# A change to a kernel

A Trainium2 kernel in raw Bass. Each change is traced through the code before it is run; then its result is given, and at the end why.

## The inputs

From the reference program:

~~~python
kernel_name = 'mk_audio_tower_d1_tok_audfeat768_r4_405c2b'
~~~

The reference program's inputs, by name, type and shape:

~~~text
x: float32 [4, 1024, 192]
L0_tok_w_dw: float32 [192, 1, 7]
L0_tok_b_dw: float32 [192]
L0_tok_w_pw: float32 [192, 192, 1]
L0_tok_b_pw: float32 [192]
L0_tok_gamma: float32 [192]
L0_tok_beta: float32 [192]
L0_attn_Wq: float32 [192, 192]
L0_attn_Wk: float32 [192, 192]
L0_attn_Wv: float32 [192, 192]
L0_attn_Wo: float32 [192, 192]
L0_ffn_Wg: float32 [192, 8]
L0_ffn_bg: float32 [8]
L0_ffn_W1: float32 [8, 192, 768]
L0_ffn_b1: float32 [8, 768]
L0_ffn_W2: float32 [8, 768, 192]
L0_ffn_b2: float32 [8, 192]
L0_ffn_Wv: float32 [192]
L0_ffn_bv: float32 []
L0_ffn_Wm: float32 [192]
L0_ffn_bm: float32 []
L0_ffn_Wo: float32 [2, 192]
L0_ffn_bo: float32 [192]
L0_ffn_bk_scale: float32 []
~~~

## The kernel

This version passes the check below. Parts that the changes do not touch are left out, as marked.

~~~python
from contextlib import ExitStack
import concourse.bass as bass
from concourse import mybir
P = 128
F32 = mybir.dt.float32
I32 = mybir.dt.int32
BF16 = mybir.dt.bfloat16
ALU = mybir.AluOpType
ACT = mybir.ActivationFunctionType
AX = mybir.AxisListType.X
B, S, D = 4, 1024, 192
DC = D // 2
TAPS = 7
HALO = TAPS // 2
N = S // 2
NT = N // P
TT = B * NT
# ... lines 18 to 23 left out
HG = HEADS // 4
HR = HD + 1
HC4 = 4 * HR
PARTS = 3
# ... lines 28 to 35 left out
FIRST_QUAD = 2 * PAIRS
E, HID = 8, 768
# ... lines 38 to 43 stand in the diff
GR = 4
SL = LCH // GR
LEVELS = CH.bit_length() - 1
GROUP_SCALE = 2.0 ** -7
ROW = D + 2
# ... lines 49 to 53 left out
class Steps:
    def __init__(self, eng, sem):
        self.eng, self.sem, self.count = eng, sem, 0
    def mark(self, ins):
        ins.then_inc(self.sem, 1)
        self.count += 1
        return ins
    def settle(self, but=0):
        self.eng.wait_ge(self.sem, self.count - but)
    def then(self, ins):
        self.mark(ins)
        self.settle()
# ... lines 66 to 68 left out
def build(nc, t):
    with ExitStack() as ctx:
        def sb(name, shape, dt=F32):
            return ctx.enter_context(nc.sbuf_tensor(name, shape, dt))
        def sem(name):
            return ctx.enter_context(nc.semaphore(name))
        ring = [ctx.enter_context(nc.psum_tensor(f"ring{i}", [P, 2, 512], F32)) for i in range(2)]
        att_all = ctx.enter_context(nc.psum_tensor("att", [P, HG, 512], F32))
        att = [att_all[:, i, :] for i in range(HG)]
        misc = ctx.enter_context(nc.psum_tensor("misc", [P, 512], F32))
        def squares(u):
# ... lines 80 to 86 stand in the diff
        wpw = sb("wpw", [DC, 2, D])
        dft_c = sb("dft_c", [DC, 2, D])
# ... lines 89 to 94 left out
        ident = sb("ident", [P, P])
        tri_strict = sb("tri_strict", [P, P])
# ... lines 97 to 100 left out
        ones = sb("ones", [P, P])
        rev = sb("rev", [P, E])
        thr = sb("thr", [P, TT])
        tidx = sb("tidx", [1, SLOT_TILES + 1])
# ... lines 105 to 125 left out
        wvrow = sb("wvrow", [P, D])
# ... lines 127 to 129 left out
        wide = sb("wide", [P, 2 * S])
# ... lines 131 to 156 left out
        x2_all = sb("x2_all", [P, TT, ROW])
# ... lines 158 to 162 left out
        lg = sb("lg", [P, TT, E + 1])
        score = sb("score", [P, TT])
        mx = sb("mx", [P, TT])
        ex = sb("ex", [P, TT, E])
        oh = sb("oh", [P, TT, E])
        key = sb("key", [P, TT, E])
# ... lines 169 to 178 stand in the diff
        score_t = sb("score_t", [TT, P])
        token_row = sb("token_row", [P, TT])
# ... lines 181 to 189 left out
        meta = sb("meta", [P, SLOT_TILES, 2])
# ... lines 191 to 193 left out
        junk = y[:].rearrange("p a b -> p (a b)")[:, 0:N]
# ... lines 195 to 198 left out
        neg_pos = sb("neg_pos", [P, 2])
        qq = sb("qq", [P, SL + 2, GR, 2, 2])
# ... lines 201 to 212 left out
        mask_l = sb("mask_l", [B * CH, LCH])
# ... lines 214 to 226 left out
        def dram(name, shape, dt=F32):
            return nc.dram_tensor(name, shape, dt, kind="Internal").ap()
        part_dram = [dram(f"{n}_parts", (PARTS, HD, HEADS, N), BF16) for n in "qk"]
        xs_dram = dram("tokens_by_expert", (SLOT_TILES * P, ROW))
        ffn_dram = dram("ffn_by_token", (B * N + SLOT_TILES * P, D + 1))
        v_lanes = ffn_dram[0:B * N, D:D + 1].rearrange("(c l) one -> c (l one)", l=LCH)
        sc_dram = dram("scores_linear", (B * N,))
# ... lines 234 to 237 left out
        s_wm = sem("moe_weights_loaded")
        s_out = sem("output_stored")
        zeroed, idle_zeroed = sem("buffers_zeroed"), sem("idle_operand_zeroed")
        conv_done = sem("conv_done")
        taps_ready, tap_sums_done, tap_sums_copied = sem("taps_ready"), sem("tap_sums_done"), sem("tap_sums_copied")
        pw_done = sem("pointwise_done")
# ... lines 244 to 253 left out
        s_part_out = [sem("q_parts_stored"), sem("k_parts_stored")]
# ... lines 255 to 271 left out
        x2_ready = sem("x2_ready")
        dve_step, pool_step, act_step = sem("dve_step"), sem("pool_step"), sem("act_step")
        ones_rows = sem("bias_rows_ready")
        t2_done, t2_copied = sem("x2_transposed"), sem("x2T_copied")
        lg_done = sem("logits_done")
        nd_ready, ex_ready, sc_ready = sem("logits_shifted"), sem("exp_ready"), sem("score_ready")
        oh_ready, cnt_done = sem("one_hot_ready"), sem("counts_done")
        pos_ready, te_ready = sem("positions_ready"), sem("tile_experts_ready")
        s_fill, s_scatter = sem("slots_filled"), [sem("first_tokens_scattered"), sem("last_tokens_scattered")]
        mask_ready, mt_done, mt_copied = sem("mask_ready"), sem("mask_transposed"), sem("mask_t_copied")
        s_mask = sem("mask_in_lanes")
        st_done, st_copied = sem("scores_transposed"), sem("score_t_copied")
        s_sc_out, s_sc_in = sem("scores_stored"), sem("scores_spread")
        s_w1a, s_w1b, s_w2 = sem("w1a_loaded"), sem("w1b_loaded"), sem("w2_loaded")
# ... lines 286 to 292 stand in the diff
        s_ys = [sem(f"expert_out_stored{i}") for i in range(2)]
        s_ffn = [sem(f"ffn_loaded{b}") for b in range(B)]
# ... lines 295 to 303 left out
        CONV = [(wdw, "w_dw"), (vec2, "vec2"), (ident, "ident")]
        FRONT = [(wpw, "w_pw"), (dft_c, "dft_c"), (cos_n, "cos_n"), (sin_n, "sin_n")]
        ATTN = [(gamma, "gamma"), (beta, "beta"), (wq, "wq"), (wk, "wk"), (wv, "wv"),
                (wo, "wo"), (pick, "pick"), (sel, "sel"), (pref, "pref"), (steps, "steps"), (ones, "ones")]
        MOE = [(tri_strict, "tri_strict"), (rev, "rev"), (thr, "thr"), (tidx, "tidx"), (wgm, "wgm"),
               (wvrow, "wvrow"), (bvcol, "bvcol"), (onecol, "onecol"), (scale3, "scale3"), (token_row, "token_row"),
               (b1t, "b1t")]
# ... lines 311 to 317 stand in the diff
            front(0)
            project(0)
# ... lines 320 to 329 left out
        def _(sp):
            def load(dst, name, s):
                sp.dma_start(dst if isinstance(dst, bass.AP) else dst[:], t[name]).then_inc(s, 16)
            def load_x(b):
                if b > 0:
                    sp.wait_ge(tap_sums_done, 1 if b == 1 else 3)
                    sp.wait_ge(conv_done, 2 * b)
# ... lines 337 to 346 left out
            def project(b):
# ... lines 348 to 357 left out
                sp.wait_ge(s_part_out[0], 16 * 2 * PARTS * (b + 1))
# ... lines 359 to 369 left out
                sp.wait_ge(s_part_out[1], 16 * 2 * PARTS * (b + 1))
# ... lines 371 to 374 left out
            sp.dma_start(xs_dram, t["empty_rows"]).then_inc(s_fill, 16)
            for dst, name in MOE:
                load(dst, name, s_wm)
            sp.dma_start(w1a[:], t["w1a"]).then_inc(s_w1a, 16)
            order(front, project, attend)
            sp.wait_ge(row_done, B)
            sp.wait_ge(conv_done, 2 * B)
            sp.wait_ge(s_stack, 16 * STACK_LOADS * B)
            sp.dma_start(w2[:], t["w2"]).then_inc(s_w2, 16)
            sp.wait_ge(s_done, NU * B)
            sp.dma_start(w1b, t["w1b"]).then_inc(s_w1b, 16)
            sp.wait_ge(wo_done, B)
# ... lines 387 to 417 stand in the diff
            sp.wait_ge(t2_done, B)
            for b in range(B):
                sp.dma_start(x2_all[:, NT * b:NT * b + NT, 0:D],
# ... lines 421 to 428 left out
        def _(pool):
# ... lines 430 to 438 left out
            def project(b):
                pass
            def attend(b):
                for n in range(NU):
                    pool.wait_ge(sq_done, NU * b + n + 1)
                    diag = squares(n)[:, :, 0:P]
                    nc.gpsimd.affine_select(diag, diag, [[0, len(UNITS[n][1])], [1, P]], ALU.is_ge, minus_one,
# ... lines 446 to 456 stand in the diff
                nc.gpsimd.indirect_dma_start(ffn_dram, bass.IndirectOffsetOnAxis(target[slot][:], 0),
                                             ys[slot], None).then_inc(s_ys[slot], 16)
            for i in range(SLOT_TILES):
                store_slots(i, i % 2)
        @block.scalar
        def _(act):
            def front(b):
                for i in range(NF):
# ... lines 465 to 469 left out
                    if i == 1:
                        nc.scalar.activation(gh[0:1, 0, D:D + NC], ring[0][0:1, i, 2 * P:2 * P + NC], ACT.Copy
                                             ).then_inc(gh_copied, 1)
                    nc.scalar.activation(gh[:, i, 0:D], ring[0][:, i, 0:D], ACT.Copy).then_inc(gh_copied, 1)
                act.wait_ge(row_done, b + 1)
                if b > 0:
                    act.wait_ge(xn_ready, b)
# ... lines 477 to 484 stand in the diff
                    j, heads = UNITS[n]
# ... lines 486 to 489 left out
                        act.wait_ge(av_done, NU * b + n - 3)
# ... lines 491 to 496 stand in the diff
                    if g == 0 and b > 0:
                        act.wait_ge(tok_done, 2 * b)
                    nc.scalar.activation(oT[:, g, :], att[g], ACT.Copy).then_inc(ot_copied, 1)
            def turned_back(b):
                act.wait_ge(back_done, b + 1)
                nc.scalar.activation(att_T, ring[0][0:DC, :, :], ACT.Copy).then_inc(back_copied, 1)
            def project(b):
# ... lines 504 to 509 left out
                nc.scalar.activation(xnT[0:DC, :, :], ring[0][0:DC, :, :], ACT.Copy).then_inc(xt_copied, 1)
                if b > 0:
                    sums(b - 1)
                for s, part, ready1, ready2, rest_ready, r, out in (
# ... lines 514 to 516 left out
                    if b > 0:
                        act.wait_ge(out, 16 * 2 * PARTS * b)
                    nc.scalar.activation(part[0][:], ring[r][0:DC, :, :], ACT.Copy).then_inc(ready1, 1)
                    act.wait_ge(rest_ready, b + 1)
                    nc.scalar.activation(part[1][:], rest, ACT.Copy).then_inc(ready2, 1)
# ... lines 522 to 539 left out
            def copy_taps(n, half):
                act.wait_ge(tap_sums_done, n + 1)
# ... lines 542 to 547 stand in the diff
                    act.wait_ge(k3_ready, B)
                if b >= 2:
                    act.wait_ge(lg_done, b - 1)
                nc.scalar.activation((xnT, x2T)[b % 2][0:DC, :, :], turn_bank(b)[0:DC, :, :],
# ... lines 552 to 563 stand in the diff
                nc.scalar.activation(xsT[slot][:], att[slot][:, 0:2 * P].rearrange("p (c n) -> p c n", c=2),
                                     ACT.Copy).then_inc(xst_copied, 1)
            def gelu(i, slot):
# ... lines 567 to 569 left out
                for c in range(HC):
                    nc.scalar.activation(hT[slot][:, c, :], ring[slot][:, c % 2, P * (c // 2):P * (c // 2) + P],
                                         ACT.Gelu_apprx_tanh, bias=b1_col[slot][:, c:c + 1]
                                         ).then_inc(gelu_done, 1)
            def pair(i, last=False):
                gelu(2 * i + 1, 1)
                copy_slots(2 * i + 2, 0)
                gelu(2 * i + 2, 0)
# ... lines 578 to 585 stand in the diff
            pair(LAST_PAIR, last=True)
        @block.vector
        def _(dve):
            st = Steps(dve, dve_step)
            def convolve(b, halves=(0, 1)):
# ... lines 591 to 593 left out
                if b > 0:
                    dve.wait_ge(pw_done, 2 * b)
                for half in halves:
                    chunks = 1 if b == 1 or (b == 0 and half == 1) else 2
                    for tap in range(TAPS):
                        for c in range(chunks):
# ... lines 600 to 605 left out
                            else:
                                st.settle(but=chunks - 1)
                                ins = nc.vector.scalar_tensor_tensor(dst, src, w, dst, ALU.mult, ALU.add)
                            st.mark(ins)
                    st.settle()
                    nc.vector.tensor_scalar(nz[:, 0:1], nz[:, 0:1], 1.0, None, ALU.mult).then_inc(conv_done, 1)
# ... lines 612 to 629 left out
            def pool(b):
                for half in range(2):
                    dve.wait_ge(pw_done, 2 * b + half + 1)
# ... lines 633 to 637 left out
                    for o in range(2):
                        st.settle(but=1 - o)
                        part = outer_inner(pooled[:, o, 0:N], half)
# ... lines 641 to 648 left out
                    nc.vector.tensor_tensor(odd[:, :, QT * half + skip:QT * half + QT], near[:, :, skip:],
                                            far[:, :, skip:], ALU.subtract).then_inc(pool_done, 1)
# ... lines 651 to 681 left out
            def project(b):
                for src, part, ready1, rest_ready, ready2, ready3 in (
# ... lines 684 to 690 left out
                    nc.vector.tensor_tensor(part[2][:], rest, part[1][:], ALU.subtract).then_inc(ready3, 1)
                    dve.wait_ge(ready3, b + 1)
                if b > 0:
                    divide(b - 1)
                    if b < B - 1:
                        convolve(b + 1, (1,))
                    add_attended(b - 1)
# ... lines 698 to 704 stand in the diff
            def divide(b):
                for a in range(2):
                    dve.wait_ge(tok_done, 2 * b + a + 1)
                    st.then(nc.vector.reciprocal(rden[:, a, :], by_token[:, a, :, HD]))
                    nc.vector.tensor_tensor(attended[:, a, :, :], by_token[:, a, :, 0:HD],
                                            rden[:, a, :, None].to_broadcast([P, 2 * HEADS, HD]), ALU.mult
                                            ).then_inc(o_ready, 1)
            def add_attended(b):
                dve.wait_ge(wo_done, b + 1)
# ... lines 714 to 719 stand in the diff
            nc.vector.memset(gh[:, 0, D:D + NC], 0.0).then_inc(gh_zeroed, 1)
# ... lines 721 to 723 left out
            nc.vector.tensor_tensor(taps, ident[0:DC, None, 0:DC].to_broadcast([DC, TAPS, DC]),
                                    wdw[:, 1, :, None].to_broadcast([DC, TAPS, DC]), ALU.mult
                                    ).then_inc(taps_ready, 1)
            dve.wait_ge(zeroed, 1)
# ... lines 728 to 779 stand in the diff
                V.tensor_copy(w1_wide[slot], w1a[:, bass.ds(e * HID, HID)]).then_inc(w1_fetched, 1)
# ... lines 781 to 813 stand in the diff
                dve.wait_ge(dn_done, i + 1)
                out = ys[slot][:, 0:D]
                V.tensor_tensor(out, att[2][:, 0:D], b2[:, bass.ds(e * D, D)], ALU.add
                                ).then_inc(ys_copied, 1)
                dve.wait_ge(ys_copied, i + 1)
                V.tensor_scalar(out, out, meta[:, bass.ds(i, 1), 0], None, ALU.mult
# ... lines 820 to 837 stand in the diff
            st.mark(V.tensor_scalar(v2[0:half, :], lanes[0:half, :], bvcol[0:half, 0:1], -V_MAX, ALU.add, ALU.max))
            st.then(V.tensor_scalar(v2[half:P, :], lanes[half:P, ::-1], bvcol[half:P, 0:1], -V_MAX,
                                    ALU.add, ALU.max))
            by_group = v2[:].rearrange("p (g l) -> p g l", g=GR)
            st.mark(V.tensor_scalar(vv[:, :, :, 0], by_group, V_MAX, -1.0, ALU.min, ALU.mult))
# ... lines 843 to 868 left out
            V.tensor_scalar(lm[0][:], whole, size[:, 3:4], None, ALU.mult).then_inc(lm_ready, 1)
# ... lines 870 to 879 left out
            dve.wait_ge(s_mask, 16)
# ... lines 881 to 935 left out
            V.tensor_scalar(f_rows, misc[:, 0:P], onecol[:, 0:1], None, ALU.add).then_inc(rows_copied, 1)
            for b in range(B):
                dve.wait_ge(ft_done, b + 1)
                for i in range(2):
                    hb = h_all[:, NT * b + 2 * i:NT * b + 2 * i + 2, :]
                    V.tensor_tensor(hb, hb, sums_of[2 * b + i][:, 0:2 * D].rearrange("p (t d) -> p t d", d=D),
                                    ALU.add).then_inc(out_ready, 1)
        @block.tensor
        def _(pe):
            def keep_clock(n, bank=att[2]):
                for _ in range(n):
                    nc.tensor.matmul(bank[:, 0:2 * P], idle[:, 0:P], idle[:], start=True, stop=True)
            def pointwise(b):
# ... lines 949 to 954 left out
                for half in range(2):
# ... lines 956 to 960 left out
                    pe.wait_ge(conv_done, 2 * b + half + 1)
# ... lines 962 to 966 left out
                    last.then_inc(pw_done, 1)
# ... lines 968 to 1058 left out
            def attend(b):
# ... lines 1060 to 1076 left out
                def values(n):
                    j, heads = UNITS[n]
                    pe.wait_ge(p_ready, NU * b + n + 1)
                    for at, h in enumerate(heads):
                        g, q = divmod(h, 4)
                        last = nc.tensor.matmul(att[g][QUAD * q:QUAD * q + QUAD, P * j:N],
                                                va[:, j, h, :], squares(n)[:, at, :],
                                                start=(j == 0), stop=(j == NT - 1))
# ... lines 1085 to 1090 stand in the diff
                            values(n - 2)
                    else:
# ... lines 1093 to 1095 left out
            def turn(b):
                pe.wait_ge(x2_ready, b + 1)
                if b >= 2:
                    pe.wait_ge(t2_copied, b - 1)
                for c in range(2):
                    for i in range(NT):
# ... lines 1102 to 1107 stand in the diff
                    for c in range(2):
                        last = nc.tensor.matmul(misc[:, at:at + E + 1],
                                                (xnT, x2T)[b % 2][0:DC + c, c, P * i:P * i + P],
                                                wgm[0:DC + c, c, :], start=(c == 0), stop=(c == 1))
                last.then_inc(lg_done, 1)
# ... lines 1113 to 1140 left out
            for b in range(1, B):
                if b + 1 < B:
                    pointwise(b + 1)
                    transform(b + 1)
# ... lines 1145 to 1178 stand in the diff
                nc.tensor.transpose(att[slot][:, 0:P], xs[slot][:, 0:P], ident[:])
                nc.tensor.transpose(att[slot][:, P:2 * P], xs[slot][:, P:2 * P], ident[:]).then_inc(xst_done, 1)
            def up(i, slot):
                pe.wait_ge(w1_fetched, 3 * i + 2)
                pe.wait_ge(xst_copied, i + 1)
                ahead(pe, gelu_done, HC * (i - 1))
                out = [ring[slot][:, c % 2, P * (c // 2):P * (c // 2) + P] for c in range(HC)]
                for c in range(HC):
                    nc.tensor.matmul(out[c], w1_wide[slot][:, P * c:P * c + P], xsT[slot][:, 0, :],
                                     start=(c < 2), stop=False)
                for c in range(HC):
                    rows = slice((D - P) * (c % 2), (D - P) * (c % 2 + 1))
                    last = nc.tensor.matmul(out[c], w1_pair[slot][rows, P * (c // 2):P * (c // 2) + P],
                                            xsT[slot][rows, 1, :], start=False, stop=(c >= HC - 2))
                last.then_inc(up_done, 1)
            def down(i, slot):
                e = pe.value_load(te_i[0:1, bass.ds(i, 1)], min_val=0, max_val=E - 1)
                ahead(pe, ys_copied, i)
                for c in range(HC):
                    if c % 2 == 0:
                        pe.wait_ge(gelu_done, HC * i + c + 2)
                    last = nc.tensor.matmul(att[2][:, 0:D], hT[slot][:, c, :],
                                            w2[:, bass.ds((e * HC + c) * D, D)],
# ... lines 1202 to 1208 stand in the diff
                turn_slots(2 * i + 2, 0, i + 2)
                down(2 * i, 0)
                up(2 * i + 2, 0)
# ... lines 1212 to 1229 stand in the diff
            nc.tensor.matmul(misc[:, 256:256 + LCH], both_ways, v_raw[0:B * CH, :], start=True, stop=True
                             ).then_inc(lanes_turned, 1)
            for i in range(LEVELS):
                at = (att[0], misc)[i % 2][:, 16 * i:16 * i + 16]
                nc.tensor.matmul(at, ident[:], unit[i], start=True, stop=False)
# ... lines 1235 to 1260 left out
def layouts(inp, np):
# ... lines 1262 to 1306 left out
    turned = 2 * B * CH - 1 - m
# ... lines 1308 to 1348 left out
~~~

## The check

Each version is built for the chip and then run in the instruction-level simulator with its race detector on. The run must end, and the outputs must be finite and agree with the reference within bounds. A version can fail by a data race, a semaphore race, a deadlock, NaN or inf, wrong values, a read of memory that it has not written, or a refusal by the build. The simulator fills memory that was never written with NaN and refuses most reads of bytes that still belong to an earlier tile. The race detector takes semaphore waits and drains, with what follows from them, as order. Queue order serves between TensorE's matmuls and transposes, except in the row-tile case below; on another engine it does not order a compute instruction's write after an earlier compute instruction's read, whatever the distance. It also counts as data races, when nothing orders them, two engines on one PSUM bank and 32-partition quadrant, reads included; two matmuls from different row tiles of one tiling mode into one bank and quadrant; and two Pool instructions in which different Q7 cores both read or both write the same 16 partitions, the cores being counted from each operand's start partition. A wait on an engine's compute instruction covers its earlier compute instructions. Most reads of SBUF or PSUM bytes last written under another tensor's name are refused, padding included.

## Change 1, to the kernel above

~~~diff
--- before.py
+++ after.py
@@ -38,6 +38,9 @@
 HC = HID // P
 UPS = HC // 2
 SLOT_TILES = TT + E - 1
+EARLY = TT - NT
+SURE = -(-(EARLY * P - E * (P - 1)) // P)
+PASSES = (slice(0, EARLY), slice(EARLY, TT))
 KEEP = int(N * (1.0 - 0.6))
 LCH = 32
 CH = N // LCH
@@ -80,7 +83,7 @@
             j, heads = UNITS[u]
             return (prob if len(heads) == 2 else prob4)[:, u % 4, :, 0:N - P * j]
         def turn_bank(b):
-            return ring[b % 2 if b < 2 else 3 - b]
+            return ring[b % 2]
         ring4 = [r[:, :, :].rearrange("p a (b n) -> p (a b) n", b=2) for r in ring]
         wdw = sb("wdw", [DC, 2, TAPS])
         vec2 = sb("vec2", [DC, 2, 2])
@@ -169,10 +172,10 @@
         cnt = sb("cnt", [P, E, TT])
         incl = sb("incl", [P, E, TT])
         excl = sb("excl", [P, E, TT])
-        et = sb("et", [P, 6, E])
+        et = sb("et", [P, 18, E])
         pos = sb("pos", [P, TT])
         pos_i = sb("pos_i", [P, TT], I32)
-        te = sb("te", [1, SLOT_TILES + 1])
+        te = sb("te", [1, 5, SLOT_TILES + 1])
         te_i = sb("te_i", [1, SLOT_TILES + 1], I32)
         mask = sb("mask", [P, TT])
         mask_t = sb("mask_t", [TT, P])
@@ -286,7 +289,7 @@
         s_xs = [sem(f"slots_loaded{i}") for i in range(2)]
         xst_done, xst_copied = sem("slots_transposed"), sem("slots_t_copied")
         up_done, gelu_done = sem("up_done"), sem("gelu_done")
-        s_meta, target_ready = sem("meta_loaded"), sem("targets_ready")
+        s_meta, target_ready = [sem("first_meta_loaded"), sem("last_meta_loaded")], sem("targets_ready")
         dn_done, ys_copied = sem("down_done"), sem("expert_out_copied")
         w1_fetched = sem("w1_fetched")
         ys_ready, vc_ready = sem("expert_out_weighted"), sem("v_col_ready")
@@ -311,7 +314,7 @@
         TILE_PAIRS = (SLOT_TILES - 1) // 2
         LAST_PAIR = TILE_PAIRS - 1
         assert SLOT_TILES % 2 == 1
-        FIRST_SCATTERS = TT // 2 + TT // 4
+        assert SURE == 5 and SURE % 2 == 1
         WARM_START, WARM_CONV = 26, 22
         WARM_PROJECT, WARM_EXPERTS, WARM_FEATURES, WARM_ROWS = 8, 32, 14, 10
         def order(front, project, attend):
@@ -387,31 +390,39 @@
             sp.dma_start(b2, t["b2"].to_broadcast([P, E * D])).then_inc(s_w2, 16)
             sp.wait_ge(xt_done, B)
             load(scan_tab, "scan_tab", s_scan)
-            sp.wait_ge(st_copied, 1)
-            sp.dma_start(sc_dram.rearrange("(t n) -> t n", n=P), score_t[:]).then_inc(s_sc_out, 16)
-            sp.wait_ge(s_sc_out, 16)
-            sp.wait_ge(conv_done, 2 * B)
-            sp.wait_ge(pw_done, 2 * B)
-            sp.dma_start(wide[:], sc_dram[None, :].to_broadcast([P, B * N])).then_inc(s_sc_in, 16)
-            sp.wait_ge(s_scatter[0], 16 * FIRST_SCATTERS)
-            sp.wait_ge(s_scatter[1], 16 * (TT - FIRST_SCATTERS))
             def load_slots(i, slot):
                 sp.dma_start(xs[slot][:, 0:D], xs_dram[bass.ds(i * P, P), 0:D]).then_inc(s_xs[slot], 16)
                 sp.dma_start(xs[slot][:, D:2 * P], xs_dram[bass.ds(i * P, P), P:D]).then_inc(s_xs[slot], 16)
+            def load_meta(part, first, last):
+                sp.dma_start(meta[:, first:last, :], xs_dram[P * first:P * last, D:ROW].rearrange(
+                    "(t p) k -> p t k", p=P)).then_inc(s_meta[part], 16)
             def load_pair(i):
                 for value, slot in ((2 * i, 1), (2 * i + 1, 0)):
                     ahead(sp, xst_done, value)
                     load_slots(value + 1, slot)
+            sp.wait_ge(s_scatter[0], 16 * EARLY)
             load_slots(0, 0)
-            sp.dma_start(meta[:], xs_dram[:, D:ROW].rearrange("(t p) k -> p t k", p=P)).then_inc(s_meta, 16)
             load_pair(0)
-            with sp.Fori(1, TILE_PAIRS) as i:
+            load_meta(0, 0, SURE)
+            load_pair(1)
+            sp.wait_ge(st_copied, 1)
+            sp.dma_start(sc_dram.rearrange("(t n) -> t n", n=P), score_t[:]).then_inc(s_sc_out, 16)
+            sp.wait_ge(s_sc_out, 16)
+            sp.wait_ge(te_ready, 2)
+            sp.wait_ge(conv_done, 2 * B)
+            sp.wait_ge(pw_done, 2 * B)
+            sp.dma_start(wide[:], sc_dram[None, :].to_broadcast([P, B * N])).then_inc(s_sc_in, 16)
+            sp.wait_ge(s_scatter[1], 16 * NT)
+            load_pair(2)
+            load_meta(1, SURE, SLOT_TILES)
+            with sp.Fori(3, TILE_PAIRS) as i:
                 load_pair(i)
-            sp.wait_ge(mt_copied, 1)
-            sp.dma_start(mask_l[:], mask_t[:]).then_inc(s_mask, 16)
+            sp.wait_ge(mask_ready, 1)
             sp.dma_start(wof, t["wof"]).then_inc(s_wof, 16)
             sp.wait_ge(lg_done, B)
             sp.dma_start(x2T[0:B * CH, 0, 0:2 * P + 4], t["row_tab"]).then_inc(s_rows, 16)
+            sp.wait_ge(mt_copied, 1)
+            sp.dma_start(mask_l[:], mask_t[:]).then_inc(s_mask, 16)
             sp.wait_ge(s_ys[0], 16 * (TILE_PAIRS + 1))
             sp.wait_ge(s_ys[1], 16 * TILE_PAIRS)
             sp.dma_start(v_raw[0:B * CH, :], v_lanes, allow_slow_non_contiguous=True).then_inc(s_lane, 16)
@@ -446,11 +457,12 @@
                                             base=0, channel_multiplier=-1).then_inc(p_ready, 1)
             order(front, project, attend)
             pool.wait_ge(s_fill, 16)
-            pool.wait_ge(x2_ready, B)
-            pool.wait_ge(pos_ready, 1)
-            for i in range(TT):
-                nc.gpsimd.indirect_dma_start(xs_dram, bass.IndirectOffsetOnAxis(pos_i[:, i:i + 1], 0),
-                                             x2_all[:, i, :], None).then_inc(s_scatter[i // FIRST_SCATTERS], 16)
+            for n, tiles in enumerate(PASSES):
+                pool.wait_ge(x2_ready, (B - 1, B)[n])
+                pool.wait_ge(pos_ready, n + 1)
+                for i in range(tiles.start, tiles.stop):
+                    nc.gpsimd.indirect_dma_start(xs_dram, bass.IndirectOffsetOnAxis(pos_i[:, i:i + 1], 0),
+                                                 x2_all[:, i, :], None).then_inc(s_scatter[n], 16)
             def store_slots(i, slot):
                 pool.wait_ge(target_ready, i + 1)
                 pool.wait_ge(vc_ready, i + 1)
@@ -477,8 +489,8 @@
                 nc.scalar.activation(y[:, :, 0:NC], ring4[1][:, :, NS:D], ACT.Copy).then_inc(a_copied, 1)
             def attend(b):
                 if b == B - 1:
-                    turned(0)
-                    turned(1)
+                    for done in range(B - 1):
+                        turned(done)
                 if b == 0:
                     act.wait_ge(s_wa, 16 * len(ATTN))
                 for n in range(NU):
@@ -491,6 +503,8 @@
                     bank = (ring if len(heads) == 2 else ring4)[n % 2]
                     nc.scalar.activation(squares(n), bank[:, :, 0:N - P * j], ACT.Square,
                                          bias=ones[:, 0:1], scale=0.25).then_inc(sq_done, 1)
+                    if b == B - 1 and n == 3:
+                        exponents(0)
             def sums(b):
                 for g in range(HG):
                     act.wait_ge(av_done, NU * b + NU - HG + g + 1)
@@ -542,6 +556,9 @@
                 nc.scalar.activation(outer_inner(conv[:, 1, :], half), att[half][0:DC, :].rearrange(
                     "p (q n) -> p q n", q=2), ACT.Identity, bias=vec2[:, 0, 1:2]).then_inc(tap_sums_copied, 1)
             copy_taps(0, 1)
+            def exponents(n):
+                act.wait_ge(nd_ready, n + 1)
+                nc.scalar.activation(ex[:, PASSES[n], :], ex[:, PASSES[n], :], ACT.Exp).then_inc(ex_ready, 1)
             def turned(b):
                 act.wait_ge(t2_done, b + 1)
                 if b == 0:
@@ -552,12 +569,8 @@
                                      ACT.Copy).then_inc(t2_copied, 1)
             order(front, project, attend)
             sums(B - 1)
-            turned(2)
             turned_back(B - 1)
             turned(B - 1)
-            act.wait_ge(nd_ready, 1)
-            nc.scalar.activation(ex[:], ex[:], ACT.Exp).then_inc(ex_ready, 1)
-            nc.scalar.activation(score[:], lg[:, :, E], ACT.Sigmoid).then_inc(sc_ready, 1)
             def copy_slots(i, slot):
                 act.wait_ge(xst_done, i + 1)
                 ahead(act, up_done, i - 1)
@@ -578,8 +591,10 @@
                 if not last:
                     copy_slots(2 * i + 3, 1)
             copy_slots(0, 0)
+            copy_slots(1, 1)
+            exponents(1)
+            nc.scalar.activation(score[:], lg[:, :, E], ACT.Sigmoid).then_inc(sc_ready, 1)
             gelu(0, 0)
-            copy_slots(1, 1)
             pair(0)
             with act.Fori(1, TILE_PAIRS - 1) as i:
                 pair(i)
@@ -698,7 +713,9 @@
                 if b == B - 1:
                     normalise_again(b - 1)
             def attend(b):
-                pass
+                if b == B - 1:
+                    choose(0)
+                    place(0)
             def normalise_again(b):
                 layernorm(lambda i: h_all[:, NT * b + i, :], lambda i: x2_all[:, NT * b + i, 0:D])
                 nc.vector.tensor_copy(nz[:, 0:1], x2_all[:, NT * b, 0:1]).then_inc(x2_ready, 1)
@@ -714,6 +731,105 @@
                 hb = h_all[:, NT * b:NT * b + NT, :].rearrange("p (a i) d -> p a i d", a=2)
                 st.then(nc.vector.tensor_tensor(hb, hb, projected, ALU.add))
                 nc.vector.tensor_copy(nz[:, 0:1], h_all[:, NT * b, 0:1]).then_inc(attn_added, 1)
+            V = nc.vector
+            (frac_base, full_end, room_end, jump, full, ends, base, more, after, base2, jump2, eight, tot) = (
+                et[:, k, :] for k in range(13))
+            width = [E * (tiles.stop - tiles.start) for tiles in PASSES]
+            def choose(n):
+                tiles = PASSES[n]
+                shape = [P, tiles.stop - tiles.start, E]
+                dve.wait_ge(s_wm, 16 * len(MOE))
+                dve.wait_ge(lg_done, (B - 1, B)[n])
+                st.then(V.tensor_copy(lg[:, tiles, :], misc[:, 0:16 * TT].rearrange(
+                    "p (t e) -> p t e", e=16)[:, tiles, 0:E + 1]))
+                le, best = lg[:, tiles, 0:E], key[:, tiles, :]
+                over = lambda ap: ap[:, tiles, None].to_broadcast(shape)
+                revb = rev[:, None, :].to_broadcast(shape)
+                st.then(V.tensor_reduce(mx[:, tiles], le, AX, ALU.max))
+                V.tensor_tensor(ex[:, tiles, :], le, over(mx), ALU.subtract).then_inc(nd_ready, 1)
+                st.then(V.tensor_tensor(best, le, over(mx), ALU.is_ge))
+                st.then(V.tensor_tensor(best, best, revb, ALU.mult))
+                st.then(V.tensor_reduce(pos[:, tiles], best, AX, ALU.max))
+                V.tensor_tensor(oh[:, tiles, :], revb, over(pos), ALU.is_equal).then_inc(oh_ready, 1)
+            def place(n):
+                tiles, w = PASSES[n], width[n]
+                nt = tiles.stop - tiles.start
+                by_expert = lambda ap: ap[:].rearrange("p e t -> p (e t)")[:, 0:w]
+                tile_of = lambda ap: by_expert(ap).rearrange("p (e t) -> p e t", e=E)
+                wide_e = lambda ap: ap[:, :, None].to_broadcast([P, E, nt])
+                wide_t = lambda ap: ap[:, None, :].to_broadcast([P, nt, E])
+                found = key[:, tiles, :]
+                dve.wait_ge(cnt_done, n + 1)
+                dve.wait_ge(oh_ready, n + 1)
+                st.then(V.tensor_copy(tile_of(cnt), misc[:, 3 * P:3 * P + w].rearrange("p (t e) -> p e t", e=E)))
+                st.then(V.tensor_tensor_scan(by_expert(incl), ones[:, 0:w], by_expert(cnt), 0.0, ALU.mult, ALU.add))
+                st.then(V.tensor_tensor(tile_of(excl), tile_of(incl), tile_of(cnt), ALU.subtract))
+                first = tile_of(excl)[:, :, 0]
+                st.then(V.tensor_tensor(tot, tile_of(incl)[:, :, nt - 1], first, ALU.subtract))
+                if n == 0:
+                    st.then(V.tensor_tensor(tile_of(cnt), wide_e(tot), thr[:, None, 1:nt + 1].to_broadcast([P, E, nt]),
+                                            ALU.is_ge))
+                    st.then(V.tensor_reduce(full, tile_of(cnt), AX, ALU.add))
+                    st.then(V.tensor_tensor_scan(ends, ones[:, 0:E], full, 0.0, ALU.mult, ALU.add))
+                    st.mark(V.tensor_scalar(full_end, ends, float(P), None, ALU.mult))
+                    st.mark(V.tensor_scalar(eight, ends[:, E - 1:E].to_broadcast([P, E]), float(E), None, ALU.add))
+                    st.then(V.tensor_tensor(base, ends, full, ALU.subtract))
+                    st.mark(V.scalar_tensor_tensor(base, base, float(P), first, ALU.mult, ALU.subtract))
+                    st.then(V.tensor_tensor(jump, eight, rev[:], ALU.subtract))
+                    st.mark(V.tensor_scalar(frac_base, jump, float(P), None, ALU.mult))
+                    st.then(V.tensor_tensor(jump, jump, ends, ALU.subtract))
+                    st.then(V.tensor_scalar(jump, jump, float(P), None, ALU.mult))
+                    here, limit, step = base, full_end, jump
+                else:
+                    st.mark(V.tensor_tensor(base2, base2, first, ALU.subtract))
+                    st.then(V.tensor_tensor(tot, tot, more, ALU.add))
+                    st.then(V.tensor_tensor(tile_of(cnt), wide_e(tot), thr[:, None, 1:nt + 1].to_broadcast([P, E, nt]),
+                                            ALU.is_gt))
+                    st.then(V.tensor_reduce(full, tile_of(cnt), AX, ALU.add))
+                    st.then(V.tensor_tensor_scan(after, ones[:, 0:E], full, 0.0, ALU.mult, ALU.add))
+                    st.then(V.tensor_tensor(jump2, after, full, ALU.subtract))
+                    st.then(V.tensor_tensor(jump2, jump2, rev[:], ALU.add))
+                    st.then(V.tensor_scalar(jump2, jump2, -1.0, float(P), ALU.add, ALU.mult))
+                    here, limit, step = base2, room_end, jump2
+                st.then(V.tensor_tensor(tile_of(excl), tile_of(excl), wide_e(here), ALU.add))
+                pre = misc[:, 2 * P:2 * P + w].rearrange("p (t e) -> p t e", e=E)
+                st.then(V.tensor_tensor(found, tile_of(excl).rearrange("p e t -> p t e"), pre, ALU.add))
+                beyond = tile_of(cnt).rearrange("p e t -> p t e")
+                st.then(V.tensor_tensor(beyond, found, wide_t(limit), ALU.is_ge))
+                st.then(V.tensor_tensor(beyond, beyond, wide_t(step), ALU.mult))
+                st.then(V.tensor_tensor(found, found, beyond, ALU.add))
+                st.then(V.tensor_tensor(found, found, oh[:, tiles, :], ALU.mult))
+                st.then(V.tensor_reduce(pos[:, tiles], found, AX, ALU.add))
+                st.then(V.tensor_copy(pos_i[:, tiles], pos[:, tiles]))
+                dve.wait_ge(ex_ready, n + 1)
+                st.mark(V.tensor_copy(x2_all[:, tiles, D + 1], token_row[:, tiles]))
+                st.then(V.tensor_reduce(mx[:, tiles], ex[:, tiles, :], AX, ALU.add))
+                V.reciprocal(x2_all[:, tiles, D], mx[:, tiles]).then_inc(pos_ready, 1)
+                te_all, te_known, over_f, over_8 = (te[:, k, :] for k in range(4))
+                at_tile = lambda ap: ap[:, :, None].to_broadcast([1, SLOT_TILES + 1, E])
+                passed = wide[0:1, 0:(SLOT_TILES + 1) * E].rearrange("p (t e) -> p t e", e=E)
+                if n == 0:
+                    st.then(V.scalar_tensor_tensor(base2, full, -float(P), tot, ALU.mult, ALU.add))
+                    st.mark(V.tensor_copy(more, base2))
+                    st.mark(V.tensor_scalar(room_end, frac_base, float(P), None, ALU.add))
+                    st.then(V.tensor_tensor(base2, base2, frac_base, ALU.add))
+                    st.then(V.tensor_tensor(passed, at_tile(tidx), ends[0:1, None, :].to_broadcast(
+                        [1, SLOT_TILES + 1, E]), ALU.is_ge))
+                    st.then(V.tensor_reduce(te_known, passed, AX, ALU.add))
+                    V.tensor_copy(te_i[:, 0:SURE], te_known[:, 0:SURE]).then_inc(te_ready, 1)
+                    st.mark(V.tensor_scalar(over_f, tidx[:], ends[0:1, E - 1:E], 0.0, ALU.subtract, ALU.max))
+                    st.then(V.tensor_scalar(over_8, tidx[:], eight[0:1, 0:1], None, ALU.subtract))
+                    st.then(V.scalar_tensor_tensor(te_known, over_f, float(E), te_known, ALU.min, ALU.add))
+                    st.then(V.scalar_tensor_tensor(te_known, passed[:, :, E - 1], -float(E), te_known, ALU.mult,
+                                                   ALU.add))
+                    st.then(V.tensor_scalar(te_all, over_8, 0.0, -float(E), ALU.is_ge, ALU.mult))
+                    st.then(V.tensor_tensor(te_known, te_known, te_all, ALU.add))
+                else:
+                    st.then(V.tensor_tensor(passed, at_tile(over_8), after[0:1, None, :].to_broadcast(
+                        [1, SLOT_TILES + 1, E]), ALU.is_ge))
+                    st.then(V.tensor_reduce(te_all, passed, AX, ALU.add))
+                    st.then(V.tensor_tensor(te_all, te_all, te_known, ALU.add))
+                    V.tensor_scalar(te_i[:, SURE:], te_all[:, SURE:], float(E - 1), None, ALU.min).then_inc(te_ready, 1)
             st.then(nc.vector.memset(nz[:], 0.0))
             st.mark(nc.vector.memset(pooled[:, :, N:N + 1], 0.0))
             st.mark(nc.vector.memset(odd[:, :, 0:1], 0.0))
@@ -728,52 +844,6 @@
             dve.wait_ge(pool_step, 1)
             convolve(0)
             order(front, project, attend)
-            divide(B - 1)
-            add_attended(B - 1)
-            normalise_again(B - 1)
-            V = nc.vector
-            dve.wait_ge(s_wm, 16 * len(MOE))
-            dve.wait_ge(lg_done, B)
-            st.then(V.tensor_copy(lg[:], misc[:, 0:16 * TT].rearrange("p (t e) -> p t e", e=16)[:, :, 0:E + 1]))
-            le = lg[:, :, 0:E]
-            def over(ap):
-                return ap[:, :, None].to_broadcast([P, TT, E])
-            st.then(V.tensor_reduce(mx[:], le, AX, ALU.max))
-            V.tensor_tensor(ex[:], le, over(mx), ALU.subtract).then_inc(nd_ready, 1)
-            revb = rev[:, None, :].to_broadcast([P, TT, E])
-            st.then(V.tensor_tensor(key[:], le, over(mx), ALU.is_ge))
-            st.then(V.tensor_tensor(key[:], key[:], revb, ALU.mult))
-            st.then(V.tensor_reduce(pos[:], key[:], AX, ALU.max))
-            V.tensor_tensor(oh[:], revb, over(pos), ALU.is_equal).then_inc(oh_ready, 1)
-            dve.wait_ge(ex_ready, 1)
-            st.mark(V.tensor_copy(x2_all[:, :, D + 1], token_row[:]))
-            st.then(V.tensor_reduce(mx[:], ex[:], AX, ALU.add))
-            st.then(V.reciprocal(x2_all[:, :, D], mx[:]))
-            dve.wait_ge(cnt_done, 1)
-            dve.wait_ge(oh_ready, 1)
-            st.then(V.tensor_copy(cnt[:], att[1][:, 0:P].rearrange("p (t e) -> p e t", e=E)))
-            flat = lambda ap: ap[:].rearrange("p e t -> p (e t)")
-            st.then(V.tensor_tensor_scan(flat(incl), ones[:], flat(cnt), 0.0, ALU.mult, ALU.add))
-            st.then(V.tensor_tensor(excl[:], incl[:], cnt[:], ALU.subtract))
-            tot, ntl, ti, tb, base = (et[:, k, :] for k in range(5))
-            st.then(V.tensor_tensor(tot, incl[:, :, TT - 1], excl[:, :, 0], ALU.subtract))
-            st.then(V.tensor_tensor(cnt[:], tot[:, :, None].to_broadcast([P, E, TT]),
-                                    thr[:, None, :].to_broadcast([P, E, TT]), ALU.is_gt))
-            st.then(V.tensor_reduce(ntl, cnt[:], AX, ALU.add))
-            st.then(V.tensor_tensor_scan(ti, ones[:, 0:E], ntl, 0.0, ALU.mult, ALU.add))
-            st.then(V.tensor_tensor(tb, ti, ntl, ALU.subtract))
-            st.then(V.scalar_tensor_tensor(base, tb, float(P), excl[:, :, 0], ALU.mult, ALU.subtract))
-            st.then(V.tensor_tensor(excl[:], excl[:], base[:, :, None].to_broadcast([P, E, TT]), ALU.add))
-            pre = att[0][:, 0:P].rearrange("p (t e) -> p t e", e=E)
-            st.then(V.tensor_tensor(key[:], excl[:].rearrange("p e t -> p t e"), pre, ALU.add))
-            st.then(V.tensor_tensor(key[:], key[:], oh[:], ALU.mult))
-            st.then(V.tensor_reduce(pos[:], key[:], AX, ALU.add))
-            V.tensor_copy(pos_i[:], pos[:]).then_inc(pos_ready, 1)
-            tiles = wide[0:1, 0:(SLOT_TILES + 1) * E].rearrange("p (t e) -> p t e", e=E)
-            st.then(V.tensor_tensor(tiles, tidx[:, :, None].to_broadcast([1, SLOT_TILES + 1, E]),
-                                    ti[0:1, None, :].to_broadcast([1, SLOT_TILES + 1, E]), ALU.is_ge))
-            st.then(V.tensor_reduce(te[:], tiles, AX, ALU.add))
-            V.tensor_scalar(te_i[:], te[:], float(E - 1), None, ALU.min).then_inc(te_ready, 1)
             def fetch_w1(i, slot):
                 e = dve.value_load(te_i[0:1, bass.ds(i, 1)], min_val=0, max_val=E - 1)
                 ahead(dve, up_done, i - 1)
@@ -781,33 +851,12 @@
                 V.tensor_copy(w1_pair[slot], w1b[:, bass.ds(e * (HID // 2), HID // 2)]).then_inc(w1_fetched, 1)
                 ahead(dve, gelu_done, HC * (i - 1))
                 V.tensor_copy(b1_col[slot], b1t[:, bass.ds(e * HC, HC)]).then_inc(w1_fetched, 1)
-            dve.wait_ge(te_ready, 1)
-            dve.wait_ge(s_w1a, 16)
-            dve.wait_ge(s_w1b, 16)
-            dve.wait_ge(s_w2, 32)
-            dve.wait_ge(s_part_out[0], 16 * 2 * PARTS * B)
-            dve.wait_ge(s_part_out[1], 16 * 2 * PARTS * B)
-            dve.wait_ge(st_done, 1)
-            V.tensor_copy(score_t[:], misc[0:TT, 256:256 + P]).then_inc(st_copied, 1)
-            fetch_w1(0, 0)
-            fetch_w1(1, 1)
-            st.then(V.memset(qq[:, 0:2, :, :, :], 0.0))
-            st.mark(V.memset(qq[:, 1, :, 0, 0:1], 1.0))
-            st.mark(V.memset(qq[:, 0, :, 0, 1:2], 1.0))
-            st.mark(V.memset(neg_pos[:, 0:1], -GROUP_SCALE))
-            st.mark(V.memset(neg_pos[:, 1:2], GROUP_SCALE))
-            st.settle()
-            dve.wait_ge(s_sc_in, 16)
-            for i in range(TT):
+            def count_higher(i):
                 b = i // NT
                 if i > 1:
                     st.settle(but=1)
                 st.mark(V.tensor_scalar((junk, junk2)[i % 2], wide[:, N * b:N * b + N], score[:, i:i + 1], None,
                                         ALU.is_gt, ALU.add, accum_out=pos[:, i:i + 1]))
-            st.settle()
-            V.tensor_scalar(mask[:], pos[:], float(KEEP), None, ALU.is_lt).then_inc(mask_ready, 1)
-            dve.wait_ge(mt_done, 1)
-            V.tensor_copy(mask_t[:], misc[0:TT, 384:384 + P]).then_inc(mt_copied, 1)
             def copy_out(i, slot, pair):
                 e = dve.value_load(te_i[0:1, bass.ds(i, 1)], min_val=0, max_val=E - 1)
                 ahead(dve, s_ys[slot], 16 * pair)
@@ -820,18 +869,47 @@
                                 ).then_inc(ys_ready, 1)
                 V.tensor_copy(target[slot][:], meta[:, bass.ds(i, 1), 1]).then_inc(target_ready, 1)
                 dve.wait_ge(ys_ready, i + 1)
-                V.tensor_tensor_reduce(junk[:, 0:D], out, wvrow[:], 1.0, 0.0, ALU.mult, ALU.add,
+                V.tensor_tensor_reduce(y[:, 3, :], out, wvrow[:], 1.0, 0.0, ALU.mult, ALU.add,
                                        ys[slot][:, D:D + 1]).then_inc(vc_ready, 1)
-            def copy_pair(i):
-                fetch_w1(2 * i + 2, 0)
-                copy_out(2 * i, 0, i)
-                fetch_w1(2 * i + 3, 1)
-                copy_out(2 * i + 1, 1, i)
-            dve.wait_ge(s_meta, 16)
-            copy_pair(0)
-            with dve.Fori(1, TILE_PAIRS) as i:
-                copy_pair(i)
+            dve.wait_ge(te_ready, 1)
+            dve.wait_ge(s_w1a, 16)
+            dve.wait_ge(s_part_out[0], 16 * 2 * PARTS * B)
+            dve.wait_ge(s_part_out[1], 16 * 2 * PARTS * B)
+            divide(B - 1)
+            dve.wait_ge(s_w1b, 16)
+            fetch_w1(0, 0)
+            fetch_w1(1, 1)
+            add_attended(B - 1)
+            normalise_again(B - 1)
+            choose(1)
+            fetch_w1(2, 0)
+            place(1)
+            dve.wait_ge(st_done, 1)
+            V.tensor_copy(score_t[:], misc[0:TT, 2 * P:3 * P]).then_inc(st_copied, 1)
+            dve.wait_ge(s_meta[0], 16)
+            dve.wait_ge(s_w2, 32)
+            dve.wait_ge(te_ready, 2)
+            for i in range(SLOT_TILES - 1):
+                if i == SURE:
+                    dve.wait_ge(s_meta[1], 16)
+                    dve.wait_ge(s_sc_in, 16)
+                copy_out(i, i % 2, i // 2)
+                if i + 3 < SLOT_TILES:
+                    fetch_w1(i + 3, (i + 3) % 2)
+                if i >= SURE and i - SURE < TT:
+                    count_higher(i - SURE)
+                if i == 0:
+                    st.then(V.memset(qq[:, 0:2, :, :, :], 0.0))
+                    st.mark(V.memset(qq[:, 1, :, 0, 0:1], 1.0))
+                    st.mark(V.memset(qq[:, 0, :, 0, 1:2], 1.0))
+                    st.mark(V.memset(neg_pos[:, 0:1], -GROUP_SCALE))
+                    st.mark(V.memset(neg_pos[:, 1:2], GROUP_SCALE))
+                if i == SURE + TT - 1:
+                    st.settle()
+                    V.tensor_scalar(mask[:], pos[:], float(KEEP), None, ALU.is_lt).then_inc(mask_ready, 1)
             copy_out(SLOT_TILES - 1, 0, TILE_PAIRS)
+            dve.wait_ge(mt_done, 1)
+            V.tensor_copy(mask_t[:], misc[0:TT, 384:384 + P]).then_inc(mt_copied, 1)
             dve.wait_ge(lanes_turned, 1)
             half = B * CH
             lanes = misc[:, 256:256 + LCH]
@@ -1085,6 +1163,8 @@
                     last.then_inc(av_done, 1)
                 for n in range(NU):
                     scores(n)
+                    if b == B - 1 and n == 6:
+                        count(0)
                     if n <= FIRST_QUAD + 1:
                         if n % 2 and n >= 3:
                             values(n - 3)
@@ -1102,6 +1182,12 @@
                         last = nc.tensor.transpose(turn_bank(b)[0:DC, c, P * i:P * i + P],
                                                    x2_all[:, NT * b + i, DC * c:DC * c + DC], ident[:])
                 last.then_inc(t2_done, 1)
+            def count(n):
+                pe.wait_ge(oh_ready, n + 1)
+                chosen = oh[:, PASSES[n], :].rearrange("p t e -> p (t e)")
+                w = chosen.shape[1]
+                nc.tensor.matmul(misc[:, 2 * P:2 * P + w], tri_strict[:], chosen, start=True, stop=True)
+                nc.tensor.matmul(misc[:, 3 * P:3 * P + w], ones[:], chosen, start=True, stop=True).then_inc(cnt_done, 1)
             def logits(b):
                 for i in range(NT):
                     at = 16 * (NT * b + i)
@@ -1145,34 +1231,25 @@
                 if b + 1 == B:
                     pe.wait_ge(s_wm, 16 * len(MOE))
                     pe.wait_ge(ones_rows, 2)
-                    turn(0)
-                    turn(1)
-                    pe.wait_ge(t2_copied, 1)
-                    logits(0)
-                    pe.wait_ge(t2_copied, 2)
-                    logits(1)
+                    for done in range(b):
+                        turn(done)
+                        if done > 0:
+                            pe.wait_ge(t2_copied, done)
+                            logits(done - 1)
+                    pe.wait_ge(t2_copied, b)
+                    logits(b - 1)
                 attend(b)
                 if b + 1 < B:
                     project(b + 1)
             pe.wait_ge(sq_done, NU * B)
-            turn(2)
+            keep_clock(8, ring[1][:, 0, :])
             turn_attended(B - 1)
-            pe.wait_ge(t2_copied, 3)
-            logits(2)
+            keep_clock(6, ring[1][:, 0, :])
             turn_back(B - 1)
-            keep_clock(4, ring[1][:, 0, :])
+            keep_clock(6, ring[1][:, 0, :])
             output(B - 1)
-            keep_clock(24)
+            keep_clock(30, ring[1][:, 0, :])
             turn(B - 1)
-            keep_clock(8)
-            pe.wait_ge(t2_copied, B)
-            logits(B - 1)
-            pe.wait_ge(oh_ready, 1)
-            ohf = oh[:].rearrange("p t e -> p (t e)")
-            nc.tensor.matmul(att[0][:, 0:P], tri_strict[:], ohf, start=True, stop=True)
-            nc.tensor.matmul(att[1][:, 0:P], ones[:], ohf, start=True, stop=True).then_inc(cnt_done, 1)
-            pe.wait_ge(sc_ready, 1)
-            nc.tensor.transpose(misc[0:TT, 256:256 + P], score[:], ident[:]).then_inc(st_done, 1)
             def turn_slots(i, slot, loads):
                 pe.wait_ge(s_xs[slot], 32 * loads)
                 ahead(pe, xst_copied, i - 1)
@@ -1202,7 +1279,6 @@
                                             start=(c == 0), stop=(c == HC - 1))
                 last.then_inc(dn_done, 1)
             pe.wait_ge(te_ready, 1)
-            pe.wait_ge(st_copied, 1)
             pe.wait_ge(s_w2, 32)
             def expert_pair(i, last=False):
                 up(2 * i + 1, 1)
@@ -1212,18 +1288,34 @@
                 if not last:
                     turn_slots(2 * i + 3, 1, i + 2)
                 down(2 * i + 1, 1)
-            pe.wait_ge(s_scatter[0], 16 * FIRST_SCATTERS)
-            keep_clock(WARM_EXPERTS)
             turn_slots(0, 0, 1)
+            turn_slots(1, 1, 1)
+            pe.wait_ge(t2_copied, B)
+            logits(B - 1)
             up(0, 0)
-            turn_slots(1, 1, 1)
-            pe.wait_ge(mask_ready, 1)
-            nc.tensor.transpose(misc[0:TT, 384:384 + P], mask[:], ident[:]).then_inc(mt_done, 1)
-            expert_pair(0)
-            with pe.Fori(1, TILE_PAIRS - 1) as i:
+            up(1, 1)
+            count(1)
+            turn_slots(2, 0, 2)
+            down(0, 0)
+            pe.wait_ge(sc_ready, 1)
+            pe.wait_ge(pos_ready, 2)
+            nc.tensor.transpose(misc[0:TT, 2 * P:3 * P], score[:], ident[:]).then_inc(st_done, 1)
+            up(2, 0)
+            turn_slots(3, 1, 2)
+            down(1, 1)
+            up(3, 1)
+            turn_slots(4, 0, 3)
+            down(2, 0)
+            up(4, 0)
+            down(3, 1)
+            pe.wait_ge(te_ready, 2)
+            turn_slots(5, 1, 3)
+            with pe.Fori(2, TILE_PAIRS - 1) as i:
                 expert_pair(i)
             expert_pair(LAST_PAIR, last=True)
             down(SLOT_TILES - 1, 0)
+            pe.wait_ge(mask_ready, 1)
+            nc.tensor.transpose(misc[0:TT, 384:384 + P], mask[:], ident[:]).then_inc(mt_done, 1)
             pe.wait_ge(ys_copied, SLOT_TILES)
             pe.wait_ge(s_scan, 16)
             pe.wait_ge(s_lane, 16)
~~~

### Trace

1. Hunks in order.
- Constants EARLY, SURE, PASSES are added. `turn_bank` becomes `ring[b % 2]`. `et` grows to 18 rows and `te` to 5 rows.
- `s_meta` becomes two semaphores. FIRST_SCATTERS is removed.
- SP: slot loads start after the first 12 scatters; meta is loaded in two parts; the score and mask loads move.
- Pool: scatters run in two passes.
- ACT: turned(0..2) go before the last attend, exp is split in two, and slot copies 0 and 1 come first.
- DVE: `choose` and `place` run per pass, `copy_out` and `fetch_w1` are interleaved with `count_higher`, and the `tensor_tensor_reduce` scratch moves to `y[:, 3, :]`.
- PE: `count(n)` goes to misc columns 256 and 384, `keep_clock` goes to ring[1], and the first expert tiles are unrolled.

2. Constants. TT=16, NT=4, E=8, so EARLY=12 and SLOT_TILES=23. SURE = ceil((1536-1016)/128) = ceil(4.06) = 5, so the assert holds. With 1536 tokens and at most 127 left over per expert, at least 5 tiles are full.

3. Can the layout exceed 23 tiles? There are F full tiles, 8 remainder tiles, and overflow of sum floor((r-1)/128), where the r sum to 2048-128F; this is at most 15-F. The total is 23. The largest r is 127+512=639, which needs 4 overflow tiles, and `thr[:, None, 1:nt + 1]` has four entries. The arithmetic fits.

4. Turn banks. turn(0), turn(2) use ring[0]; turn(1), turn(3) use ring[1]. turn(2) waits `t2_copied` 1, which covers the ACT read of turn(0). Before attend(3), PE waits `t2_copied` 3, so scores find both rings read. ACT turned(2) overwrites xnT after `lg_done` 1. This closes.

5. misc bank. Does DVE read while PE writes? choose(0) reads after `lg_done` 3, and count(0) waits `oh_ready` 1, which comes after that copy. place(0) reads misc before `pos_ready` 1; logits(3) waits `t2_copied` 4, which needs `x2_ready` 4, issued by DVE after place(0). count(1) waits `oh_ready` 2. The score transpose waits `pos_ready` 2. The mask transpose waits `mask_ready`. The lane matmul waits `s_lane`, which SP issues after `mt_copied`. The visible users are ordered; whether hidden PE code writes misc during place(0) is not shown.

6. keep_clock on ring[1] after output(B-1): would this meet DVE's read of `projected`? The definition is in left-out lines and stays open. The same holds for `by_token` during the call after turn_attended.

7. Deadlock trace.
- SP loads 0, then 1, then 2 after `xst_done` 1, meta 0..4, then 3 at `xst_done` 2 and 4 at `xst_done` 3.
- PE turns 0 and 1, runs logits(3), up(0) (`w1_fetched` 2), up(1) (`w1_fetched` 5 of 6), count(1), then turns 2, so `xst_done` is 3.
- DVE fetch_w1(2) needs `up_done` 1 and `gelu_done` 6. ACT gelu(0) follows exponents(1), which needs `nd_ready` 2 from choose(1), earlier on DVE.
- up(2) needs `w1_fetched` 8, before place(1). up(3) needs 11, from fetch_w1(3) after copy_out(0), whose down(0) is already issued.
- PE turns 5 at `s_xs[1]` 96, then loops. Pair 2 does up(5), turn 6 with 128 on `s_xs[0]`, down(4). The last pair does up(21), turn 22, down(20), up(22), down(21), and down(22) follows. No cycle appears.

8. xs_dram. SP reads tiles 0..4 while the last four scatters may be in flight. Those go to remainder or overflow rows at tile F or above, with F at least 5. The rows are disjoint. The 16 scatters were already mutually unordered in a passing version, so the detector works on the rows themselves.

9. wide. place(0) writes `wide[0:1, 0:192]`. DVE has finished convolve(3) and pool(3) waited `pw_done` 8. place(1) writes it before `te_ready` 2, which SP awaits before its load. Ordered.

10. Same-engine hazards in place(0). `Steps.mark` increments only; `then` increments and waits. The check does not let DVE queue order stand between an earlier read and a later write. Now the lines:
`st.then(V.tensor_tensor(jump, eight, rev[:], ALU.subtract))` settles.
`st.mark(V.tensor_scalar(frac_base, jump, float(P), None, ALU.mult))` reads `jump`, no wait.
`st.then(V.tensor_tensor(jump, jump, ends, ALU.subtract))` writes `jump`; its settle comes after issue.
Is anything between the second and third? No wait, no drain. The views are the same 8 fp32 columns, et row 3. The write follows an unawaited read of those bytes. The Trainium skill's page on VectorE describes a pipeline flush as a start-to-start gap, not a visibility fence, so it supplies no semaphore order either.

11. Is a similar case present later? `st.mark(V.tensor_copy(more, base2))` reads base2; `st.mark(V.tensor_scalar(room_end, ...))` has no wait; `st.then(V.tensor_tensor(base2, base2, frac_base, ALU.add))` writes base2. The only settle precedes the copy. This is a second write after an unawaited read.

12. Contrast with neighbours. `V.tensor_copy(te_i[:, 0:SURE], ...)` reads te_known, and te_known is rewritten after the `over_8` settle, which covers the copy. pos, read for oh, is rewritten after `dve.wait_ge(oh_ready, n + 1)`. mx, read for ex, is rewritten after `ex_ready`. `full_end` and `eight` read ends, which nothing rewrites. In the else branch base2 and tot are distinct rows. Only the pairs of steps 10 and 11 lack a wait.

13. Remaining places. `over_8` and `te_known` are te rows 2 and 1, kept from place(0) to place(1). The mask count ends at i=20, within range(22). The score copy reads misc after `st_done`.

14. Weighing. The jump pair is met on every schedule during attend(3), before any expert work, and the base2 pair follows shortly. The numbers would probably stay right, since each write trails its read element by element, but the detector counts the pair as unordered. The keep_clock bank question is only possible and later. The forecast is a data race, reported first on the `jump` row of `et`.

Verdict before the run: it fails with a data race (chance of passing: 8 in 100).

### Result

The version passed the check. It also gave the right result on a Trainium2 chip.

## Why change 1 passed

A near version failed with a data race:

~~~text
PsumBankConflict: PSUM bank conflict (core 0): PE WRITE(ring1) and the earlier Activation READ(ring1) both use PSUM bank 2, partitions 0-31, and nothing orders them: the earlier instruction is Activation instruction #119 and engine PE is only synchronized with Activation instructions through #118.
Prior Instruction I-946 : ACT Activation wait:S[x2_transposed]>=2 out=[dt.float32@x2T_set:[[1024, 96], [1, 1024]]] in=[dt.float32@ring1_set:[[1024, 96], [1, 1024]], 0, 1, 0] func=ActivationFunctionType.Copy  update:S[x2T_copied]++1
[cut]
~~~

From that version to this one:

~~~diff
--- before.py
+++ after.py
@@ -84,5 +84,5 @@
             return (prob if len(heads) == 2 else prob4)[:, u % 4, :, 0:N - P * j]
         def turn_bank(b):
-            return ring[b % 2 if b < 2 else 3 - b]
+            return ring[b % 2]
         ring4 = [r[:, :, :].rearrange("p a (b n) -> p (a b) n", b=2) for r in ring]
         wdw = sb("wdw", [DC, 2, TAPS])
~~~

With the guard in `turn` left as it is, the bank map had to change along with the order of the transposes. PE now runs `turn(0)`, `turn(1)`, a wait for `t2_copied` 1, `logits(0)`, then `turn(2)`. Inside `turn`, the guard `pe.wait_ge(t2_copied, b - 1)` asks only for 1 when b is 2, so it covers ACT's read in `turned(0)` and not the one in `turned(1)`.

With `return ring[b % 2]`, `turn(2)` writes ring[0], the bank that `turned(0)` has read. `turn(3)` writes ring[1] and waits for 2, which covers `turned(1)`.

The near version kept `ring[b % 2 if b < 2 else 3 - b]`, which sends `turn(2)` to ring[1]. The message shows this: I-946 waits `x2_transposed` >= 2 and reads ring1, so it is the copy of `turned(1)`. PE is synchronized only through the Activation instruction before it. The PE writer's id is cut, but the printed code leaves `turn(2)`: it writes ring[1] after a wait for `t2_copied` 1 only, and `attend(3)` comes after the wait for 3.

In the kernel before the change the old map was safe against the read in `turned(1)` because PE waited for `t2_copied` 2 before `logits(1)`, and `turn(2)` came after that. The deciding rule is in the message and on the PSUM skill page: two engines on one bank and quadrant need an order.

The trace in hindsight. Step 10 went wrong, and step 11 after it. Step 10 took `st.mark(V.tensor_scalar(frac_base, jump, ...))` followed by the write of `jump` as a certain race. Step 11 said the same of `V.tensor_copy(more, base2)` and the later write of `base2`.

Both pairs stand in the passing version, and no race was reported. The check as worded says queue order does not cover a write after a read on this engine, so the printed material does not explain the acceptance. The trace treated that sentence as certain for two in-order DVE operations over identical bytes. The skill page measures stale reads after writes, not this direction. Step 10 cited the page's statement that the flush is no visibility fence as support, and step 14 made it "every schedule" while granting that the numbers would stay right. A less certain ranking was due.

Step 4 reached the real risk correctly but did not compare the old map, where `3 - b` gives ring[1] for b = 2 against a wait of 1. Step 13 has one wrong row: the unpacking `te_all, te_known, over_f, over_8` over `range(4)` makes `over_8` row 3 of `te`, and row 2 is `over_f`. Its conclusion stands, because place(1) writes neither `over_8` nor `te_known`. The other recounted numbers hold.

To carry over. When a change moves a PSUM writer earlier past a wait, recompute for each trip which bank it takes and whether the remaining wait count covers the last reader of that bank.
